# A change to a kernel

A Trainium2 kernel in raw Bass. Each change is traced through the code before it is run; then its result is given, and at the end why.

## The inputs

From the reference program:

~~~python
kernel_name = 'mk_flamingo_gated_d4_seqx_r8_6b99dd'
~~~

The reference program's inputs, by name, type and shape:

~~~text
x: float32 [8, 256, 128]
ctx_1024: float32 [8, 512, 128]
itok_BxS_8_8191: int32 [8, 256]
itok_BxS2_1_8191: int32 [8, 512]
mask_BxSxS2_if1: int32 [8, 256, 512]
mask_SxS2_bk0: bool [256, 512]
mask_BxS2_bk1: bool [8, 512]
g_xattn: float32 [4]
g_ffn: float32 [4]
L0_xattn_Wq: float32 [128, 128]
L0_xattn_bq: float32 [128]
L0_xattn_Wk: float32 [128, 128]
L0_xattn_bk: float32 [128]
L0_xattn_Wv: float32 [128, 128]
L0_xattn_bv: float32 [128]
L0_xattn_Wo: float32 [128, 128]
L0_xattn_bo: float32 [128]
L0_ffn_Wg: float32 [128, 8]
L0_ffn_W1: float32 [8, 128, 512]
L0_ffn_b1: float32 [8, 512]
L0_ffn_W2: float32 [8, 512, 128]
L0_ffn_b2: float32 [8, 128]
L1_xattn_w_query: float32 [128, 16, 64]
L1_xattn_b_query: float32 [16, 1, 64]
L1_xattn_w_value: float32 [128, 16, 64]
L1_xattn_b_value: float32 [16, 1, 64]
L1_xattn_w_key: float32 [128, 16, 64]
L1_xattn_b_key: float32 [16, 1, 64]
L1_xattn_w_projection: float32 [16, 128, 64]
L1_xattn_b_projection: float32 [1, 128]
L1_ffn_rhs: float32 [128, 128]
L2_xattn_W_q: float32 [128, 128]
L2_xattn_W_k: float32 [128, 128]
L2_xattn_W_v: float32 [128, 128]
L2_xattn_W_o: float32 [128, 128]
L2_ffn_router_W: float32 [128, 15]
L2_ffn_router_b: float32 [15]
L2_ffn_sW1: float32 [128, 128]
L2_ffn_sb1: float32 [128]
L2_ffn_sW2: float32 [128, 128]
L2_ffn_sb2: float32 [128]
L2_ffn_eW1: float32 [15, 128, 128]
L2_ffn_eb1: float32 [15, 128]
L2_ffn_eW2: float32 [15, 128, 128]
L2_ffn_eb2: float32 [15, 128]
L3_xattn_Wq: float32 [128, 128]
L3_xattn_bq: float32 [128]
L3_xattn_Wk: float32 [128, 128]
L3_xattn_bk: float32 [128]
L3_xattn_Wv: float32 [128, 128]
L3_xattn_bv: float32 [128]
L3_xattn_Wo: float32 [128, 128]
L3_xattn_bo: float32 [128]
L3_ffn_weight: float32 [128, 128]
L3_ffn_bias: float32 [128]
~~~

## The kernel

This version passes the check below. Parts that the changes do not touch are left out, as marked.

~~~python
from contextlib import ExitStack
import numpy as np
import concourse.bass as bass
from concourse import mybir
P = 128
B, S, S2, D = 8, 256, 512, 128
NTILE = B * S // P
QT = S // P
KT = S2 // P
CHUNK = 512
NCHUNK = B * S // CHUNK
HEADS = 16
# ... lines 13 to 22 left out
class Phase:
    used = []
    def __init__(self, nc, name):
        self.nc, self.name, self.stack = nc, name, ExitStack()
# ... lines 27 to 31 left out
    def sb(self, name, shape, dt=F32):
        return self.stack.enter_context(self.nc.sbuf_tensor(f"{self.name}_{name}", shape, dt))
    def ps(self, name, shape, dt=F32):
        return self.stack.enter_context(self.nc.psum_tensor(f"{self.name}_{name}", shape, dt))
    def sem(self, name):
        handle = self.nc.alloc_semaphore(f"{self.name}_{name}")
        Phase.used.append(handle)
        return handle
    @staticmethod
    def clear_used(nc):
        nc.clear_and_free_semaphores(Phase.used)
        nc.all_engine_barrier()
        Phase.used.clear()
    def block(self):
        return self.nc.Block(no_gpsimd_drain=True)
# ... lines 47 to 52 stand in the diff
        ones_done, cast_done = ph.sem("ones_done"), ph.sem("cast_done")
        raw_gates = ph.sb("raw_gates", [P, 8])
        res.qkv_in, res.ctx_in = ph.sem("qkv_in"), [ph.sem(f"ctx_in{i}") for i in range(CTX_LOADS)]
# ... lines 56 to 58 left out
        with ph.block() as block:
            @block.sync
            def _(sp):
                sp.dma_start(res.b_raw[:], io["b_rows"].unsqueeze(0)).then_inc(bias_in, 16)
# ... lines 63 to 68 left out
                for i in range(CTX_LOADS):
                    n = NTILE // CTX_LOADS
                    sp.dma_start(res.ctxT[:, n * i:n * i + n], io["ctxT"].rearrange("d (t n c) -> d t n c", n=P, c=2)[:, n * i:n * i + n]).then_inc(res.ctx_in[i], 16)
# ... lines 72 to 92 left out
            def _(dve):
                dve.memset(res.ones[:], 1.0).then_inc(ones_done, 1)
                dve.memset(res.onesb[:], 1.0).then_inc(ones_done, 1)
                dve.wait_ge(loaded, 16)
                dve.tensor_copy(res.identb[:], res.ident[:]).then_inc(cast_done, 1)
                dve.wait_ge(cast_done, 1)
                dve.wait_ge(ones_done, 2)
                for c in range(NCHUNK):
# ... lines 101 to 106 stand in the diff
        dve.bn_stats(res.stats[:, tile, :].rearrange("p o s -> p (o s)"), res.X[:, tile, :].rearrange("p o d -> p (o d)")).then_inc(stats_done, 1)
    dve.wait_ge(stats_done, base + n)
# ... lines 109 to 111 left out
def norm_phase(nc, io, res, name, transposed=True, router=None):
    with Phase(nc, name) as ph:
        std = ph.sb("std", [P, NTILE])
        r0 = ph.sb("r0", [P, NTILE])
        rr = ph.sb("rr", [P, NTILE])
# ... lines 117 to 122 stand in the diff
            @block.vector
            def _(dve):
# ... lines 125 to 151 left out
            def _(act):
                act.wait_ge(var_done, 1)
                act.activation(std[:], var_eps[:], ACT.Sqrt).then_inc(std_done, 1)
                if transposed:
                    for c in range(NCHUNK):
                        act.wait_ge(turned, c + 1)
                        act.copy(res.xnT[:, c * CHUNK:(c + 1) * CHUNK], psT[c % 2][:]).then_inc(copied, 1)
# ... lines 159 to 161 left out
                if router:
                    router.sync(sp)
# ... lines 164 to 169 stand in the diff
                        pe.wait_ge(xn_done, 3 * c + 3)
                        pe.wait_ge(xn_pool, c + 1)
# ... lines 172 to 180 left out
def store_phase(nc, io, res):
    with Phase(nc, "store") as ph:
        stored = ph.sem("stored")
        with ph.block() as block:
            @block.sync
            def _(sp):
                sp.dma_start(io["out"].rearrange("(t p) d -> p t d", p=P), res.X[:]).then_inc(stored, 16)
                sp.wait_ge(stored, 16)
# ... lines 189 to 191 left out
def layer0_attention(nc, io, res):
    scale = 1.0 / float(np.sqrt(L0_E))
    with Phase(nc, "a0") as ph:
        O = ph.sb("O", [P, NTILE, D])
        attend_layer0(nc, io, res, ph, O, scale)
        with Phase(nc, "a0o") as po:
            project_out(nc, io, res, po, O, "L0_WoT", "L0_bo", res.gates[:, 0:1], res.queue)
def attend_layer0(nc, io, res, outer, O, scale):
    n_chunks = B * S2 // CHUNK
    ctxT = res.ctxT
    LEAD = 4
    wide_scale = 1.0 / float(np.sqrt(WIDE_E))
# ... lines 204 to 210 stand in the diff
        m0 = [ph.sb(f"m0_{i}", full) for i in range(2)]
        sc = [ph.sb(f"sc_{i}", full) for i in range(2)]
# ... lines 213 to 217 left out
        osum = ph.sb("osum", [P, 2, rows])
# ... lines 219 to 225 stand in the diff
        minus_i = ph.sb("minus_i", [P, P], BF16)
        psF = ph.ps("psF", [P, 6 * rows])
        psS = ph.ps("psS", [P, 2 * rows])
        psV = ph.ps("psV", [P, 2 * rows])
        psP = [ph.ps(f"psP{i}", [P, CHUNK]) for i in range(2)]
        psK = ph.ps("psK", [P, CHUNK])
        m1 = ph.ps("m1", full)
        rec = m1[:, 0].rearrange("p h s -> p (h s)")[:, 0:rows]
        psR = psK[0:1, 0:D]
        qkv_made, qkv_out = ph.sem("qkv_made"), ph.sem("qkv_out")
# ... lines 236 to 248 stand in the diff
            return v.rearrange("p (o s h) -> p o h s", o=1, h=L0_HEADS).to_broadcast(full)
# ... lines 250 to 257 left out
        with ph.block() as block:
# ... lines 259 to 285 left out
            def _(sp):
                sp.dma_start(res.wq1[:], io["L1_wq"]).then_inc(w_in, 16)
                sp.dma_start(w1k[:], io["L1_wk"]).then_inc(w_in, 16)
                sp.dma_start(w1v[:], io["L1_wv"]).then_inc(w_in, 16)
# ... lines 290 to 297 left out
                with sp.Fori(0, n_chunks) as n:
                    one = bass.ds(n, 1)
                    for g in range(W_PAIRS // 2):
                        sp.wait_ge(wide_out, n_wide * n + 2 * g + 2)
                        sp.dma_start(res.wide_k[one, :, 2 * g:2 * g + 2].rearrange("o p a k -> (o p) a k"), k_stage[g][:]).then_inc(wk_stored[g], 16)
                    for l in range(2):
                        sp.wait_ge(k_cut[l], 3 * n + 3)
                        for part in range(3):
# ... lines 306 to 312 stand in the diff
            def _(pe):
                def wide(n, i):
                    m = n * n_wide + i
                    if m >= 2:
                        pe.wait_ge(wide_out, m - 1)
                    keys = ctxT[:, 2 * n:2 * n + 2].rearrange("d t n c -> d (t n c)")
                    if i < W_PAIRS:
                        pe.matmul(psP[m % 2][:], w1k[:, i * P:(i + 1) * P], keys, start=True, stop=True).then_inc(wide_made, 1)
                    else:
                        k, c = (i - W_PAIRS) // VC, (i - W_PAIRS) % VC
                        pe.matmul(psP[m % 2][:], keys[:, k * P:(k + 1) * P], w1v[:, c * CHUNK:(c + 1) * CHUNK], start=True, stop=True).then_inc(wide_made, 1)
                def keys_made(n, l):
# ... lines 325 to 328 left out
                    keys = ctxT[:, 2 * n:2 * n + 2].rearrange("d t n c -> d (t n c)")
# ... lines 330 to 411 left out
            def _(act):
# ... lines 413 to 415 left out
                def copy_qkv(t):
                    act.wait_ge(qkv_made, t + 1)
                    act.copy(first_of(t), psF[:]).then_inc(qkv_out, 1)
                def cut(n, l, part, first):
# ... lines 420 to 422 left out
                    act.copy(parts[l][:, part, :], psK[:]).then_inc(k_cut[l], 1)
                def wide_keys(n, g, first):
                    if not first:
                        act.wait_ge(wk_stored[g], 16 * n)
                    for p in range(2 * g, 2 * g + 2):
                        act.wait_ge(wide_made, n * n_wide + p + 1)
                        act.activation(k_stage[g][:, p % 2, :], psP[p % 2][:], ACT.Identity, bias=b1k[:, p:p + 1]).then_inc(wide_out, 1)
                def wide_values(n, k, first):
                    if not first:
                        act.wait_ge(wv_stored[k], 16 * n)
                    for c in range(VC):
                        i = W_PAIRS + k * VC + c
                        act.wait_ge(wide_made, n * n_wide + i + 1)
                        act.copy(v_stage[k][:, c * CHUNK:(c + 1) * CHUNK], psP[i % 2][:]).then_inc(wide_out, 1)
# ... lines 437 to 440 left out
                act.copy(res.bias_row1[:], psR).then_inc(row_out, 1)
                act.activation(res.q_bias[:], b1q[:], ACT.Identity, scale=wide_scale).then_inc(bias_out, 1)
                def pair(i, ahead, first=False):
# ... lines 444 to 454 left out
                    cut(i, 1, 2, first)
# ... lines 456 to 462 stand in the diff
                    pair(i, True)
# ... lines 464 to 468 left out
            def _(dve):
# ... lines 470 to 483 left out
                def back(t, b, first=False):
# ... lines 485 to 487 left out
                    dve.tensor_tensor(pv1[:], ex[b][:], spread_kv(psV[:]), ALU.mult).then_inc(pv1_done, 1)
# ... lines 489 to 496 left out
                    dve.tensor_tensor(O[:, bass.ds(t, 1), :].rearrange("p o (r e) -> p (o r) e", e=L0_E),
                                      osum[:].rearrange("p e r -> p r e"),
                                      rec.unsqueeze(2).to_broadcast([P, rows, L0_E]), ALU.mult).then_inc(norm_done, 1)
# ... lines 500 to 508 left out
def project_out(nc, io, res, ph, O, wo_name, bo_name, gate, constants):
    wo = ph.sb("wo", [P, D])
    bo = ph.sb("bo", [P, D])
    OT = [ph.sb(f"OT{i}", [P, CHUNK]) for i in range(2)]
    psT = [ph.ps(f"psT{i}", [P, CHUNK]) for i in range(2)]
# ... lines 514 to 529 stand in the diff
                if c >= 2:
                    pe.wait_ge(copied, c - 1)
# ... lines 532 to 536 left out
            for c in range(NCHUNK):
# ... lines 538 to 542 left out
                for k in range(4):
                    y = psY[c % 2][:, k * P:(k + 1) * P]
# ... lines 545 to 548 left out
        def _(act):
            for c in range(NCHUNK):
                act.wait_ge(turned, c + 1)
                if c >= 2:
                    act.wait_ge(projected, c - 1)
# ... lines 554 to 559 stand in the diff
                x = res.X[:, 4 * c:4 * c + 4, :].rearrange("p t d -> p (t d)")
                dve.scalar_tensor_tensor(x, psY[c % 2][:], gate, x, ALU.mult, ALU.add).then_inc(added, 1)
# ... lines 562 to 564 left out
L0_EXPERTS, L0_HIDDEN, L0_CAPACITY = 8, 512, 256
ROW_HALVES = L0_CAPACITY // P
class QueueConstants:
    def __init__(self, ph):
        self.wg, self.iota = ph.sb("wg", [P, L0_EXPERTS]), ph.sb("iota", [P, L0_EXPERTS])
        self.tri_f, self.tri = ph.sb("tri_f", [P, P]), ph.sb("tri", [P, P], BF16)
        self.lane, self.tile_no = ph.sb("lane", [P, 1]), ph.sb("tile_no", [P, NTILE])
        self.place_f, self.place = ph.sb("place_f", [P, L0_CAPACITY]), ph.sb("place", [P, L0_CAPACITY], BF16)
    def sync(self, sp, io, sem):
        sp.dma_start(self.wg[:], io["L0_Wg"]).then_inc(sem, 16)
        sp.dma_start(self.iota[:], io["c_iota"][0:L0_EXPERTS].partition_broadcast(P)).then_inc(sem, 16)
        sp.dma_start(self.tri_f[:], io["c_tri"]).then_inc(sem, 16)
        sp.dma_start(self.lane[:], io["c_lane"].unsqueeze(1)).then_inc(sem, 16)
        sp.dma_start(self.tile_no[:], io["c_iota"].partition_broadcast(P)).then_inc(sem, 16)
        sp.dma_start(self.place_f[:], io["c_place"].partition_broadcast(P)).then_inc(sem, 16)
        sp.wait_ge(sem, 96)
class Router:
    def __init__(self, ph, io, res, E, top_k, w_name, b_name, constants=None):
        self.constants = constants
        self.io, self.res, self.E, self.top_k, self.w_name, self.b_name = io, res, E, top_k, w_name, b_name
        self.wide = [P, NTILE, E]
        if constants:
            self.wg, self.iota = constants.wg, constants.iota
        else:
            self.wg, self.bg, self.iota = ph.sb("wg", [P, E]), ph.sb("bg", [P, E]), ph.sb("iota", [P, E])
        self.prob = ph.sb("prob", [P, NTILE, E])
        self.top, self.den, self.rec = ph.sb("top", [P, NTILE]), ph.sb("den", [P, NTILE]), ph.sb("rec", [P, NTILE])
        self.val, self.idx, self.idxf = ph.sb("val", [P, NTILE, 8]), ph.sb("idx", [P, NTILE, 8], U32), ph.sb("idxf", [P, NTILE, 8])
        self.onehot = ph.sb("onehot", [P, top_k, NTILE, E])
        self.psL = ph.ps("psL", [P, NTILE, E])
        self.w_in, self.logits, self.biased, self.topped, self.shifted, self.exped, self.summed, self.inverted, self.normed = (
            ph.sem(n) for n in ("router_in", "logits", "biased", "topped", "shifted", "exped", "summed", "inverted", "normed"))
        self.sorted_, self.indexed, self.floated, self.hot = (ph.sem(n) for n in ("sorted", "indexed", "floated", "hot"))
# ... lines 598 to 603 left out
    def sync(self, sp):
        io, E, w_name, b_name = self.io, self.E, self.w_name, self.b_name
        if self.constants:
            return
        sp.dma_start(self.wg[:], io[w_name]).then_inc(self.w_in, 16)
        sp.dma_start(self.iota[:], io["c_iota"][0:E].partition_broadcast(P)).then_inc(self.w_in, 16)
        if b_name:
            sp.dma_start(self.bg[:], io[b_name].partition_broadcast(P)).then_inc(self.w_in, 16)
    def scalar(self, act):
        act.wait_ge(self.shifted, 1)
        act.activation(self.prob[:], self.prob[:], ACT.Exp).then_inc(self.exped, 1)
    def vector(self, dve):
# ... lines 616 to 619 left out
        if b_name:
            dve.tensor_tensor(self.prob[:], self.psL[:], self.bg[:].unsqueeze(1).to_broadcast(wide), ALU.add).then_inc(self.biased, 1)
# ... lines 622 to 626 left out
        dve.tensor_tensor(self.prob[:], self.prob[:], self.top[:].unsqueeze(2).to_broadcast(wide), ALU.subtract).then_inc(self.shifted, 1)
# ... lines 628 to 632 left out
        dve.tensor_tensor(self.prob[:], self.prob[:], self.rec[:].unsqueeze(2).to_broadcast(wide), ALU.mult).then_inc(self.normed, 1)
# ... lines 634 to 641 left out
        dve.wait_ge(self.floated, 1)
        for k in range(top_k):
# ... lines 644 to 654 stand in the diff
        with Phase(nc, "f0r") as ph:
            router = Router(ph, io, res, E, 2, "L0_Wg", None, res.queue)
            norm_phase(nc, io, res, "n1", router=router)
            queue_up(nc, io, res, ph, router, xn_dram, y_dram, weight, token, target)
        queued_experts(nc, io, res, xn_dram, y_dram, weight, token, target)
def queue_up(nc, io, res, ph, router, xn_dram, y_dram, weight, token, target):
    E, capacity = L0_EXPERTS, L0_CAPACITY
# ... lines 662 to 668 stand in the diff
    psC = [ph.ps(f"psC{k}", wide) for k in range(2)]
    psT = ph.ps("psT", [P, E])
    psTab = ph.ps("psTab", [3 * E, capacity])
    psI = ph.ps("psI", [P, ROW_HALVES, 3 * E])
# ... lines 673 to 675 left out
    parts = ph.sb("parts", [P, 2, NTILE, 3, E], BF16)
    hot = ph.sb("hot", [P, 2, NTILE, capacity], BF16)
# ... lines 678 to 705 stand in the diff
            last.then_inc(counted, 1)
            for k in range(2):
                pe.matmul(psC[k][:], queue.tri[:], chose[:, k], start=True, stop=False, skip_group_check=True)
                for t in range(NTILE - 1):
                    last = pe.matmul(psC[k][:, t + 1:, :], res.onesb[:], chose[:, k, t:t + 1, :].to_broadcast([P, NTILE - 1 - t, E]),
# ... lines 711 to 720 left out
            for half in range(ROW_HALVES):
                last = pe.transpose(psI[:, half, :], table[:, half * P:(half + 1) * P], res.ident[0:3 * E, 0:3 * E])
# ... lines 723 to 729 stand in the diff
                    pool.tensor_scalar(row_no[:, half, e:e + 1], queue.lane[:], float(2 * N_TOKENS + e * capacity + half * P + 2 * P), None,
# ... lines 731 to 733 left out
            for k in range(2):
                pool.tensor_tensor(parts[:, k, :, 0, :], onehot[:, k], tile_one[:].unsqueeze(2).to_broadcast(wide), ALU.mult).then_inc(parts_made, 1)
                pool.tensor_tensor(parts[:, k, :, 1, :], onehot[:, k], queue.lane[:].unsqueeze(2).to_broadcast(wide), ALU.mult).then_inc(parts_made, 1)
                pool.tensor_scalar(parts[:, k, :, 2, :], onehot[:, k], float(k), None, ALU.mult).then_inc(parts_made, 1)
        @block.vector
        def _(dve):
# ... lines 740 to 752 left out
            for k in range(2):
# ... lines 754 to 757 left out
                else:
                    dve.tensor_tensor(count[:, 1], psC[1][:], first[:].unsqueeze(1).to_broadcast(wide), ALU.add).then_inc(step, 1)
# ... lines 760 to 775 left out
            dve.wait_ge(rows_named, 1 + E * ROW_HALVES)
# ... lines 777 to 793 left out
def queued_experts(nc, io, res, xn_dram, y_dram, weight, token, target):
    E, H = L0_EXPERTS, L0_HIDDEN
    HC = H // P
    C = L0_CAPACITY
    AHEAD = 4
    with Phase(nc, "f0e") as ph:
# ... lines 800 to 803 left out
        xg = ph.sb("xg", [P, E, ROW_HALVES, D])
        xgT = [ph.sb(f"xgT{i}", [P, C]) for i in range(2)]
        hT = [ph.sb(f"hT{i}", [P, HC, C]) for i in range(2)]
        y = ph.sb("y", [P, E, ROW_HALVES, D])
# ... lines 808 to 818 stand in the diff
            def _(sp):
# ... lines 820 to 823 left out
                    sp.dma_start(b2[b][0:1, :], io["L0_b2"][e:e + 1]).then_inc(w_in[b], 16)
# ... lines 825 to 833 stand in the diff
                    sp.dma_start(yg[:, 4 * c:4 * c + 4].rearrange("p t k d -> p t (k d)"),
                                 rows.rearrange("(t p k) d -> p t (k d)", p=P, k=2)).then_inc(y_in[c], 16)
            @block.gpsimd
            def _(pool):
                def gather(e):
                    for r in range(ROW_HALVES):
# ... lines 840 to 843 left out
                for e in range(E):
                    pool.wait_ge(y_copied, e + 1)
                    for r in range(ROW_HALVES):
                        pool.indirect_dma_start(out=y_dram, out_offset=bass.IndirectOffsetOnAxis(ap=target[:, r, e:e + 1], axis=0),
# ... lines 848 to 851 left out
            def _(pe):
                def turn(e):
                    pe.wait_ge(x_in[e], 16 * ROW_HALVES)
                    if e >= 2:
                        pe.wait_ge(x_copied, e - 1)
# ... lines 857 to 862 stand in the diff
                    if e + 1 < E:
# ... lines 864 to 866 left out
                    for k in range(HC):
# ... lines 868 to 873 stand in the diff
                        pe.matmul(psY[b][:, r, :], res.ones[:], b2[b][:], start=True, stop=False)
                        for k in range(HC):
                            pe.wait_ge(acted, e * HC + k + 1)
                            last = pe.matmul(psY[b][:, r, :], hT[b][:, k, r * P:(r + 1) * P], w2[b][:, k, :], start=False, stop=(k == HC - 1))
# ... lines 878 to 883 stand in the diff
                    if e >= 2:
                        act.wait_ge(made, e - 1)
# ... lines 886 to 894 left out
            def _(dve):
# ... lines 896 to 900 left out
                for b in range(2):
                    dve.memset(b2[b][:], 0.0).then_inc(zeroed, 1)
                copy_x(0)
                for e in range(E):
# ... lines 905 to 911 stand in the diff
                        dve.scalar_tensor_tensor(res.X[:, t, :], yg[:, t, 0, :], weight[:, 0, t:t + 1], res.X[:, t, :],
# ... lines 913 to 920 left out
class SharedRouter(Router):
    def __init__(self, ph, io, res, combine):
        super().__init__(ph, io, res, 15, 3, "L2_router_W", "L2_router_b")
        self.combine = combine
        self.mask = ph.sb("mask", [P, NTILE, 15])
        self.shared_done, self.step = ph.sem("shared_done"), ph.sem("route_step")
    def shared(self, dve):
        dve.tensor_copy(self.combine[:, 0, :], self.res.gates[:, 6:7].to_broadcast([P, NTILE])).then_inc(self.shared_done, 1)
# ... lines 929 to 940 left out
class DenseRouter(SharedRouter):
    def __init__(self, ph, io, res, combine):
        super().__init__(ph, io, res, combine)
        E = L2_EXPERTS
        self.w1, self.w2 = ph.sb("w1", [P, E, D]), ph.sb("w2", [P, E, D])
        self.b1, self.b2 = ph.sb("b1", [P, E]), ph.sb("b2", [E, D])
        self.weights_in = [ph.sem(f"weights_in{g}") for g in range(L2_LOADS)]
    def sync(self, sp):
        super().sync(sp)
        io, n = self.io, L2_EXPERTS // L2_LOADS
        sp.dma_start(self.b1[:], io["L2_b1"]).then_inc(self.weights_in[0], 16)
        sp.dma_start(self.b2[:], io["L2_b2"]).then_inc(self.weights_in[0], 16)
        for g in range(L2_LOADS):
            some = slice(n * g, n * g + n)
            sp.dma_start(self.w1[:, some, :], io["L2_W1"][some].rearrange("e d h -> d e h")).then_inc(self.weights_in[g], 16)
            sp.dma_start(self.w2[:, some, :], io["L2_W2"][some].rearrange("e h d -> h e d")).then_inc(self.weights_in[g], 16)
def layer2_experts(nc, io, res):
    E = L2_EXPERTS
    LEAD, H_RING, B2_TURN = 3, 3, 6
    with Phase(nc, "f2") as outer:
# ... lines 961 to 963 left out
        with Phase(nc, "f2e") as ph:
# ... lines 965 to 970 left out
            psY = [ph.ps(f"psY{i}", [P, 4, D]) for i in range(2)]
            psB = ph.ps("psB", [P, 4, D])
            hidden, acted, made, added = (ph.sem(n) for n in ("hidden", "acted", "made", "added"))
            c_turned, c_copied, b2_made, b2_added = (ph.sem(n) for n in ("c_turned", "c_copied", "b2_made", "b2_added"))
            with ph.block() as block:
                @block.tensor
                def _(pe):
                    def hide(e, c):
# ... lines 979 to 983 left out
                        pe.matmul(psH[n % H_RING][:], w1[:, e, :], res.xnT[:, c * CHUNK:(c + 1) * CHUNK], start=True, stop=True).then_inc(hidden, 1)
                    def give(e, c):
# ... lines 986 to 992 left out
                        last.then_inc(made, 1)
# ... lines 994 to 1020 left out
                def _(act):
                    def hide(e):
                        if e == 0:
                            act.wait_ge(weights_in[0], 64)
                        for c in range(NCHUNK):
                            n = e * NCHUNK + c
                            if e > LEAD:
                                act.wait_ge(made, (e - LEAD - 1) * NCHUNK + c + 1)
                            act.wait_ge(hidden, n + 1)
                            act.activation(hT[e % (LEAD + 1)][:, c * CHUNK:(c + 1) * CHUNK], psH[n % H_RING][:], ACT.Relu, bias=b1[:, e:e + 1]).then_inc(acted, 1)
                            if e == B2_TURN + LEAD:
                                act.wait_ge(c_turned, c + 1)
                                act.copy(cT[:, 4 * c:4 * c + 4, :], psB[0:E]).then_inc(c_copied, 1)
# ... lines 1034 to 1037 left out
                def _(dve):
                    router.shared(dve)
                    router.vector(dve)
                    for e in range(E):
                        for c in range(NCHUNK):
                            m = e * NCHUNK + c
                            dve.wait_ge(made, m + 1)
# ... lines 1045 to 1062 left out
HEAD_E = D // HEADS
PAIRS = HEADS // 2
# ... lines 1065 to 1074 left out
HALF = HEADS // 2
class LayerTwo:
    name, weights, keys, q_bias = "a2", "L2", 0, False
    scale = 1.0 / float(np.sqrt(HEAD_E))
    gate, sink, slopes = 2, 1.0, True
class LayerThree:
    name, weights, keys, q_bias = "a3", "L3", 1, True
# ... lines 1082 to 1085 left out
class NarrowBuffers:
    def __init__(self, nc, ph):
        self.k_op = [ph.sb(f"k_op{i}", [P, PAIRS, S2], BF16) for i in range(RING)]
        self.q_op = [ph.sb(f"q_op{i}", [P, PAIRS, S], BF16) for i in range(RING)]
        self.values = [ph.sb(f"values{i}", [P, KT, HEADS, V_COLS]) for i in range(RING)]
        self.wq, self.wv, self.wo = ([ph.sb(f"{n}{i}", [P, D]) for i in range(2)] for n in ("wq", "wv", "wo"))
        self.bq, self.bv, self.bo = ph.sb("bq", [P, 1]), ph.sb("bv", [P, 1]), ph.sb("bo", [1, D])
        self.pos_scr = nc.dram_tensor("pos_parts", [B, 3, S2], BF16).ap()
# ... lines 1094 to 1107 left out
class NarrowConstants:
    def __init__(self, ph, nb, keys):
        self.nb = nb
        self.slopes, self.slopes_b = ph.sb("slopes", [9, HEADS, S]), ph.sb("slopes_b", [9, HEADS, S], BF16)
        self.pos = ph.sb("pos", [B, S2], I32)
        self.posf, self.posr = ph.sb("posf", [B, S2]), ph.sb("posr", [B, S2])
        self.pos_parts = ph.sb("pos_parts", [B, 3, S2], BF16)
        self.const_in, self.filled, self.ones_set = (ph.sem(n) for n in ("const_in", "filled", "ones_set"))
        self.slopes_cut, self.pos_cut, self.placed, self.weights_in = (ph.sem(n) for n in ("slopes_cut", "pos_cut", "placed", "weights_in"))
        self.keys, self.ones_made, nb.first_keys = keys, ph.sem("ones_made"), ph.sem("first_keys")
    def sync(self, sp, io):
        nb = self.nb
        sp.dma_start(self.pos[:], io["key_pos"]).then_inc(self.const_in, 16)
        sp.dma_start(self.slopes[:], io["c_slopes"]).then_inc(self.const_in, 16)
        for i, w in enumerate(("L2", "L3")):
            for tile, name in ((nb.wq, "_WqT"), (nb.wv, "_WvT"), (nb.wo, "_WoT")):
                sp.dma_start(tile[i][:], io[w + name]).then_inc(self.weights_in, 16)
        sp.dma_start(nb.bq[:], io["L3_bq"].unsqueeze(1)).then_inc(self.weights_in, 16)
        sp.dma_start(nb.bv[:], io["L3_bv"].unsqueeze(1)).then_inc(self.weights_in, 16)
        sp.dma_start(nb.bo[:], io["L3_bo"].unsqueeze(0)).then_inc(self.weights_in, 16)
        sp.wait_ge(self.pos_cut, 5)
        sp.dma_start(nb.pos_scr, self.pos_parts[:]).then_inc(self.placed, 16)
        sp.wait_ge(self.slopes_cut, 1)
        for r in range(RING):
            for j in range(2):
                at = j * GROUP_ROWS + HEAD_ROWS
                sp.dma_start(nb.q_op[r][at:at + 9], self.slopes_b[:, j * PAIRS:(j + 1) * PAIRS, :]).then_inc(self.placed, 16)
        sp.wait_ge(self.ones_made, 1)
        nb.load_keys(sp, self.keys, 0, 0, nb.first_keys)
        sp.wait_ge(self.placed, 16 * (2 * RING + 1))
        nb.load_positions(sp, 0, 0, nb.first_keys)
        sp.wait_ge(self.weights_in, 16 * 9)
    def scalar(self, act):
        act.wait_ge(self.const_in, 32)
        act.copy(self.slopes_b[:], self.slopes[:]).then_inc(self.slopes_cut, 1)
        act.wait_ge(self.slopes_cut, 1)
# ... lines 1144 to 1174 left out
class MaskConstants:
    def __init__(self, ph, nb, io, keys):
        self.nb, self.io = nb, io
        self.tri_i, self.triT_i = ph.sb("tri_i", [P, QT, S2], U8), ph.sb("triT_i", [P, KT, S], U8)
        self.padT_i, self.pad_i = ph.sb("padT_i", [P, B, KT], U8), ph.sb("pad_i", [P, B, S2], U8)
        self.mask_in, self.mask_done = ph.sem("mask_in"), ph.sem("mask_done")
        self.keys, nb.first_keys = keys, ph.sem("first_keys")
    def gpsimd(self, pool):
        nb, io = self.nb, self.io
# ... lines 1184 to 1197 left out
def narrow_attention(nc, io, res, cfg):
    rows = HEAD_ROWS + (9 if cfg.slopes else 0)
    with Phase(nc, cfg.name) as ph:
# ... lines 1201 to 1260 left out
        with ph.block() as block:
# ... lines 1262 to 1335 left out
            def _(pe):
# ... lines 1337 to 1403 left out
                def step(v, r, turn, inner=False):
                    take_max, take_exp, finish = inner or v < B, inner or v >= 1, inner or v >= 2
# ... lines 1406 to 1460 left out
            def _(act):
# ... lines 1462 to 1479 left out
                def step(v, r, turn, inner=False):
                    take_max, take_exp, finish = inner or v < B, inner or v >= 1, inner or v >= 2
# ... lines 1482 to 1500 left out
            def _(dve):
# ... lines 1502 to 1550 left out
                def step(v, r, turn, inner=False):
                    take_max, take_exp, finish = inner or v < B, inner or v >= 1, inner or v >= 2
# ... lines 1553 to 1580 left out
WIDE_E = 64
WIDE_V = HEADS * WIDE_E
W_PAIRS = HEADS // 2
VC = WIDE_V // CHUNK
def layer1_attention(nc, io, res):
# ... lines 1586 to 1589 left out
    with Phase(nc, "a1") as ph:
# ... lines 1591 to 1609 left out
        psQ, psT, psY = psX[:, 0:S], psX[0:HALF * QT, S:S + P], psX[:, S:2 * S]
        k_in, v_in = ([ph.sem(f"{n}{i}") for i in range(2)] for n in ("k_in", "v_in"))
        part_in, part_cast = [ph.sem(f"part_in{i}") for i in range(K_RING)], ph.sem("part_cast")
        zeroed, q_made, q_cast = ph.sem("zeroed"), ph.sem("q_made"), ph.sem("q_cast")
# ... lines 1614 to 1642 left out
        with ph.block() as block:
# ... lines 1644 to 1708 left out
            def _(pe):
# ... lines 1710 to 1764 left out
                def step(v, r, turn, inner=False):
                    take_max, take_exp, finish = inner or v < B, inner or v >= 1, inner or v >= 2
# ... lines 1767 to 1814 left out
            def _(act):
# ... lines 1816 to 1830 left out
                def step(v, r, turn, inner=False):
                    take_max, take_exp, finish = inner or v < B, inner or v >= 1, inner or v >= 2
# ... lines 1833 to 1857 left out
            def _(dve):
# ... lines 1859 to 1877 left out
                def step(v, r, turn, inner=False):
                    take_max, take_exp, finish = inner or v < B, inner or v >= 1, inner or v >= 2
# ... lines 1880 to 1910 left out
def layer1_int8(nc, io, res):
    with Phase(nc, "q1") as ph:
# ... lines 1913 to 1925 left out
        psY = [ph.ps(f"psY{i}", [P, 4, D]) for i in range(2)]
        w_in, step, w_turned, w_copied = (ph.sem(n) for n in ("w_in", "step", "w_turned", "w_copied"))
        x_step, w_rounded, stats_done, aggr_done = (ph.sem(n) for n in ("x_step", "w_rounded", "stats_done", "aggr_done"))
        rounded, turned, copied, made, scaled, added = (ph.sem(n) for n in ("rounded", "turned", "copied", "made", "scaled", "added"))
        with ph.block() as block:
# ... lines 1931 to 1938 left out
            def _(dve):
# ... lines 1940 to 1970 left out
                for c in range(NCHUNK):
                    dve.wait_ge(made, c + 1)
# ... lines 1973 to 1984 left out
            def _(pe):
# ... lines 1986 to 1997 left out
                for c in range(NCHUNK):
# ... lines 1999 to 2006 left out
                    last.then_inc(made, 1)
            @block.scalar
            def _(act):
                for c in range(NCHUNK):
                    act.wait_ge(turned, c + 1)
                    act.copy(xq[:, c * CHUNK:(c + 1) * CHUNK], psT[c % 2][:]).then_inc(copied, 1)
                ahead.scalar(act)
def layer3_ternary(nc, io, res):
    with Phase(nc, "q3") as ph:
# ... lines 2016 to 2028 left out
        psY = [ph.ps(f"psY{i}", [P, 4, D]) for i in range(2)]
        w_in, step, x_reduced, x_turned, x_topped, w_reduced, w_summed = (
            ph.sem(n) for n in ("w_in", "step", "x_reduced", "x_turned", "x_topped", "w_reduced", "w_summed"))
        rounded, ternary, turned, copied, made, scaled, added = (
            ph.sem(n) for n in ("rounded", "ternary", "turned", "copied", "made", "scaled", "added"))
        with ph.block() as block:
# ... lines 2035 to 2039 left out
            def _(dve):
# ... lines 2041 to 2063 left out
                for c in range(NCHUNK):
                    dve.wait_ge(made, c + 1)
# ... lines 2066 to 2073 left out
            def _(pe):
# ... lines 2075 to 2088 left out
                for c in range(NCHUNK):
# ... lines 2090 to 2095 left out
                    last.then_inc(made, 1)
            @block.scalar
            def _(act):
                for c in range(NCHUNK):
                    act.wait_ge(turned, c + 1)
                    act.copy(xq[:, c * CHUNK:(c + 1) * CHUNK], psT[c % 2][:]).then_inc(copied, 1)
# ... lines 2102 to 2142 left out
def build(nc, io):
    res = Resident()
    with Phase(nc, "res") as ph:
        res.X = ph.sb("X", [P, NTILE, D])
        res.xn = ph.sb("xn", [P, NTILE, D])
        res.xnT = ph.sb("xnT", [P, NTILE * P])
        res.stats, res.mv = ph.sb("stats", [P, NTILE, 6]), ph.sb("mv", [P, NTILE, 2])
        res.gates = ph.sb("gates", [P, 8])
        res.ident = ph.sb("ident", [P, P])
        res.identb = ph.sb("identb", [P, P], BF16)
        res.ones = ph.sb("ones", [P, P])
        res.onesb = ph.sb("onesb", [P, P], BF16)
        with Phase(nc, "ahead") as pa:
            res.wq1 = pa.sb("wq1", [P, WIDE_V])
            res.q_bias = pa.sb("q_bias", [P, W_PAIRS])
            res.wo1 = pa.sb("wo1", [P, W_PAIRS, D])
            res.bias_row1 = pa.sb("bias_row1", [1, D])
            res.keys = [nc.dram_tensor(f"keys{i}", [B, 2, 3, HEAD_E, PAIRS, S2], BF16).ap() for i in (2, 3)]
# ... lines 2161 to 2175 stand in the diff
        with Phase(nc, "narrow") as pn:
# ... lines 2177 to 2181 left out
            Phase.clear_used(nc)
            with Phase(nc, "masks") as pm:
# ... lines 2184 to 2194 left out
    io = {
        "x": a["x"].reshape(B * S, D),
        "ctxT": np.ascontiguousarray(a["ctx_1024"].reshape(B * S2, D).T),
        "g_xattn": a["g_xattn"], "g_ffn": a["g_ffn"],
        "c_ident": np.eye(P, dtype=np.float32),
    }
# ... lines 2201 to 2209 left out
        io[name] = io[name].reshape(D, PAIRS, 2, HEAD_E).transpose(0, 2, 3, 1).reshape(D, D)
    for name in ("L3_bq", "L3_bk"):
        io[name] = io[name].reshape(PAIRS, 2, HEAD_E).transpose(1, 2, 0).reshape(D)
# ... lines 2213 to 2219 left out
    io = {n: nc.dram_tensor(f"in_{n}", v.shape, mybir.dt.from_np(v.dtype), kind="ExternalInput").ap() for n, v in arrays.items()}
# ... lines 2221 to 2224 left out
~~~

## The check

Each version is built for the chip and then run in the instruction-level simulator with its race detector on. The run must end, and the outputs must be finite and agree with the reference within bounds. A version can fail by a data race, a semaphore race, a deadlock, NaN or inf, wrong values, a read of memory that it has not written, or a refusal by the build. The simulator fills memory that was never written with NaN and refuses most reads of bytes that still belong to an earlier tile.

## Change 1, to the kernel above

~~~diff
--- before.py
+++ after.py
@@ -47,6 +47,7 @@
 class Resident:
     pass
 CTX_LOADS = 4
+IDLE_MATMULS = 36
 def load_phase(nc, io, res):
     with Phase(nc, "load") as ph:
         loaded, gates_in, gates_done = ph.sem("loaded"), ph.sem("gates_in"), ph.sem("gates_done")
@@ -101,6 +102,9 @@
                     dve.wait_ge(x_in[c], 16)
                     tile_stats(dve, res, 4 * c, 4, 4 * c, stats_done, aggr_done)
                 dve.wait_ge(aggr_done, NTILE)
+def keep_busy(pe, res, bank, n):
+    for _ in range(n):
+        pe.matmul(bank, res.identb[:], res.onesb[:], start=True, stop=True)
 def tile_stats(dve, res, t, n, base, stats_done, aggr_done):
     for k in range(n):
         tile = bass.ds(t + k, 1)
@@ -117,6 +121,7 @@
         rstd = ph.sb("rstd", [P, NTILE])
         var_eps = ph.sb("var_eps", [P, NTILE])
         psT = [ph.ps(f"psT{i}", [P, CHUNK]) for i in range(2)]
+        psI = ph.ps("psI", [P, P])
         var_done, std_done, newton = ph.sem("var_done"), ph.sem("std_done"), ph.sem("newton")
         xn_done, xn_pool, turned, copied = ph.sem("xn_done"), ph.sem("xn_pool"), ph.sem("turned"), ph.sem("copied")
         with ph.block() as block:
@@ -164,6 +169,7 @@
             @block.tensor
             def _(pe):
                 if transposed:
+                    keep_busy(pe, res, psI[:], IDLE_MATMULS)
                     for c in range(NCHUNK):
                         if c >= 2:
                             pe.wait_ge(copied, c - 1)
@@ -204,7 +210,7 @@
     full = [P, L0_GROUPS, L0_HEADS, L0_KEYS]
     rows = L0_GROUPS * L0_HEADS
     k_stage = [outer.sb(f"k_stage{i}", [P, 2, S2]) for i in range(4)]
-    v_stage = [outer.sb(f"v_stage{i}", [P, WIDE_V]) for i in range(KT)]
+    v_stage = [outer.sb(f"v_stage{i}", [P, WIDE_V]) for i in range(KT - 1)]
     parts = [outer.sb(f"parts{i}", [P, 3, CHUNK], BF16) for i in range(2)]
     with Phase(nc, "a0a") as ph:
         first = ph.sb("first", [P, NTILE, 6 * rows])
@@ -219,7 +225,7 @@
         m0_done, m1_done, add_done, max_done = (ph.sem(n) for n in ("m0_done", "m1_done", "add_done", "max_done"))
         sub_done, exp_done, pv0_done, pv1_done = (ph.sem(n) for n in ("sub_done", "exp_done", "pv0_done", "pv1_done"))
         den_done, rec_done, osum_done, norm_done = (ph.sem(n) for n in ("den_done", "rec_done", "osum_done", "norm_done"))
-        w1k, w1v = ph.sb("w1k", [P, WIDE_V]), ph.sb("w1v", [P, WIDE_V])
+        w1k, w1v = ph.sb("w1k", [P, WIDE_V]), res.w1v
         b1q, b1k = ph.sb("b1q", [P, W_PAIRS]), ph.sb("b1k", [P, W_PAIRS])
         b1v, b1p = ph.sb("b1v", [P, W_PAIRS]), ph.sb("b1p", [1, D])
         wk = [ph.sb(f"wk{i}", [P, D]) for i in range(2)]
@@ -236,13 +242,13 @@
         second_made, v_second_made = ph.sem("second_made"), ph.sem("v_second_made")
         w_in, row_made, row_out, bias_out = ph.sem("w_in"), ph.sem("row_made"), ph.sem("row_out"), ph.sem("bias_out")
         wide_made, wide_out = ph.sem("wide_made"), ph.sem("wide_out")
-        wk_stored, wv_stored = [ph.sem(f"wk_stored{i}") for i in range(4)], [ph.sem(f"wv_stored{i}") for i in range(KT)]
+        wk_stored, wv_stored = [ph.sem(f"wk_stored{i}") for i in range(4)], [ph.sem(f"wv_stored{i}") for i in range(KT - 1)]
         minus_done = ph.sem("minus_done")
         k_made, k_cut = [ph.sem(f"k_made{i}") for i in range(2)], [ph.sem(f"k_cut{i}") for i in range(2)]
         k_stored = [ph.sem(f"k_stored{i}") for i in range(2)]
         res.stores = [(s, 96) for s in k_stored] + [(s, 16) for s in wk_stored + wv_stored]
         n_w = 10
-        n_wide = W_PAIRS + KT * VC
+        n_wide = W_PAIRS + (KT - 1) * VC
         def spread_q(v):
             return v.rearrange("p (l h o) -> p l h o", h=L0_HEADS, o=1).to_broadcast(full)
         def spread_kv(v):
@@ -306,7 +312,7 @@
                             for j in range(2):
                                 sp.dma_start(res.keys[l][one, j, part].rearrange("o e t k -> (o e t) k"),
                                              parts[l][j * GROUP_ROWS:(j + 1) * GROUP_ROWS, part, :]).then_inc(k_stored[l], 16)
-                    for k in range(KT):
+                    for k in range(KT - 1):
                         sp.wait_ge(wide_out, n_wide * n + W_PAIRS + VC * (k + 1))
                         sp.dma_start(res.wide_v[one, :, k].rearrange("o p c -> (o p) c"), v_stage[k][:]).then_inc(wv_stored[k], 16)
             @block.tensor
@@ -456,7 +462,7 @@
                     wide_values(i, 1, first)
                     if ahead:
                         copy_qkv(2 * i + LEAD + 1)
-                    for k in range(2, KT):
+                    for k in range(2, KT - 1):
                         wide_values(i, k, first)
                 pair(0, True, True)
                 with act.Fori(1, n_chunks - LEAD // 2) as i:
@@ -514,16 +520,20 @@
     psY = [ph.ps(f"psY{i}", [P, CHUNK]) for i in range(2)]
     w_in, turned, copied, projected, added = (ph.sem(n) for n in ("w_in", "turned", "copied", "projected", "added"))
     stats_done, aggr_done, zeroed = ph.sem("stats_done"), ph.sem("aggr_done"), ph.sem("zeroed")
-    constants_in = ph.sem("constants_in")
+    constants_in, y_zeroed = ph.sem("constants_in"), ph.sem("y_zeroed")
+    zeros = ph.sb("zeros", [P, 2 * D])
     with ph.block() as block:
         @block.sync
         def _(sp):
             sp.dma_start(wo[:], io[wo_name]).then_inc(w_in, 16)
-            sp.wait_ge(zeroed, 1)
+            sp.wait_ge(zeroed, 2)
             sp.dma_start(bo[0:1, :], io[bo_name].unsqueeze(0)).then_inc(w_in, 16)
             for sem, count in res.stores:
                 sp.wait_ge(sem, count * (B * S2 // CHUNK))
+            sp.dma_start(res.y_dram[0:2 * NTILE * P].rearrange("(p n k) d -> p n (k d)", p=P, k=2),
+                         zeros[:].unsqueeze(1).to_broadcast([P, NTILE, 2 * D])).then_inc(y_zeroed, 16)
             constants.sync(sp, io, constants_in)
+            sp.wait_ge(y_zeroed, 16)
         @block.tensor
         def _(pe):
             def turn(c):
@@ -554,6 +564,7 @@
                 act.copy(OT[c % 2][:], psT[c % 2][:]).then_inc(copied, 1)
         @block.vector
         def _(dve):
+            dve.memset(zeros[:], 0.0).then_inc(zeroed, 1)
             dve.memset(bo[:], 0.0).then_inc(zeroed, 1)
             for c in range(NCHUNK):
                 dve.wait_ge(projected, c + 1)
@@ -644,11 +655,37 @@
             dve.tensor_tensor(self.onehot[:, k], self.iota[:].unsqueeze(1).to_broadcast(wide),
                               self.idxf[:, :, k:k + 1].to_broadcast(wide), ALU.is_equal).then_inc(self.hot, 1)
         dve.wait_ge(self.hot, top_k)
+class LateValues:
+    def __init__(self, ph, res, chunks, banks=None):
+        self.res, self.chunks = res, chunks
+        self.stage = [ph.sb(f"late{j}", [P, WIDE_V]) for j in range(len(chunks))]
+        self.ps = banks or [ph.ps(f"psV{i}", [P, CHUNK]) for i in range(2)]
+        self.made, self.out, self.stored = ph.sem("late_made"), ph.sem("late_out"), ph.sem("late_stored")
+    def tensor(self, pe):
+        for j, n in enumerate(self.chunks):
+            keys = self.res.ctxT[:, 2 * n:2 * n + 2].rearrange("d t n c -> d (t n c)")[:, (KT - 1) * P:KT * P]
+            for c in range(VC):
+                m = VC * j + c
+                if m >= 2:
+                    pe.wait_ge(self.out, m - 1)
+                pe.matmul(self.ps[m % 2][:], keys, self.res.w1v[:, c * CHUNK:(c + 1) * CHUNK], start=True, stop=True).then_inc(self.made, 1)
+    def scalar(self, act):
+        for j in range(len(self.chunks)):
+            for c in range(VC):
+                m = VC * j + c
+                act.wait_ge(self.made, m + 1)
+                act.copy(self.stage[j][:, c * CHUNK:(c + 1) * CHUNK], self.ps[m % 2][:]).then_inc(self.out, 1)
+    def sync(self, sp):
+        for j, n in enumerate(self.chunks):
+            sp.wait_ge(self.out, VC * (j + 1))
+            sp.dma_start(self.res.wide_v[n, :, KT - 1], self.stage[j][:]).then_inc(self.stored, 16)
+    def finish(self, sp):
+        sp.wait_ge(self.stored, 16 * len(self.chunks))
 def layer0_experts(nc, io, res):
     E = L0_EXPERTS
     with Phase(nc, "f0") as outer:
         xn_dram = nc.dram_tensor("f0_xn", [NTILE * P, D], F32).ap()
-        y_dram = nc.dram_tensor("f0_y", [2 * NTILE * P + E * L0_CAPACITY, D], F32).ap()
+        y_dram = res.y_dram
         weight = outer.sb("weight", [P, 2, NTILE])
         token = outer.sb("token", [P, ROW_HALVES, E], I32)
         target = outer.sb("target", [P, ROW_HALVES, E], I32)
@@ -662,7 +699,6 @@
     wide, flat = [P, NTILE, E], [P, 2, NTILE]
     N_TOKENS = NTILE * P
     queue, onehot, val, idxf = res.queue, router.onehot, router.val, router.idxf
-    zeros = ph.sb("zeros", [P, 2 * D])
     tile_one = ph.sb("tile_one", [P, NTILE])
     row_no = ph.sb("row_no", [P, ROW_HALVES, E])
     chose = ph.sb("chose", [P, 2, NTILE, E], BF16)
@@ -678,28 +714,29 @@
     table = ph.sb("table", [3 * E, capacity])
     tile_rows, lane_rows = ph.sb("tile_rows", [P, ROW_HALVES, E]), ph.sb("lane_rows", [P, ROW_HALVES, E])
     empty, away = ph.sb("empty", [P, ROW_HALVES, E]), ph.sb("away", [P, ROW_HALVES, E])
-    xn_out, y_zeroed, zero_made = ph.sem("xn_out"), ph.sem("y_zeroed"), ph.sem("zero_made")
+    xn_out = ph.sem("xn_out")
     counted, step, parts_made, hot_made = ph.sem("counted"), ph.sem("step"), ph.sem("parts_made"), ph.sem("hot_made")
     tabled, table_out, table_turned = ph.sem("tabled"), ph.sem("table_out"), ph.sem("table_turned")
     iota_cast, row_made, ones_cast, rows_named = ph.sem("iota_cast"), ph.sem("row_made"), ph.sem("ones_cast"), ph.sem("rows_named")
+    late = LateValues(ph, res, range(B // 2))
     with ph.block() as block:
         @block.sync
         def _(sp):
             sp.dma_start(xn_dram.rearrange("(t p) d -> p t d", p=P), res.xn[:]).then_inc(xn_out, 16)
-            sp.wait_ge(zero_made, 1)
-            sp.dma_start(y_dram[0:2 * N_TOKENS].rearrange("(p n k) d -> p n (k d)", p=P, k=2),
-                         zeros[:].unsqueeze(1).to_broadcast([P, NTILE, 2 * D])).then_inc(y_zeroed, 16)
+            late.sync(sp)
             sp.wait_ge(xn_out, 16)
-            sp.wait_ge(y_zeroed, 16)
+            late.finish(sp)
         @block.scalar
         def _(act):
             act.copy(queue.tri[:], queue.tri_f[:]).then_inc(ones_cast, 1)
             act.copy(queue.place[:], queue.place_f[:]).then_inc(iota_cast, 1)
             router.scalar(act)
+            late.scalar(act)
             act.wait_ge(router.hot, 2)
             act.copy(chose[:], onehot[:]).then_inc(ones_cast, 1)
         @block.tensor
         def _(pe):
+            late.tensor(pe)
             pe.wait_ge(ones_cast, 2)
             for t in range(NTILE):
                 last = pe.matmul(psT[:], res.onesb[:], chose[:, 0, t, :], start=(t == 0), stop=(t == NTILE - 1))
@@ -723,7 +760,6 @@
             last.then_inc(table_turned, 1)
         @block.gpsimd
         def _(pool):
-            pool.memset(zeros[:], 0.0).then_inc(zero_made, 1)
             pool.tensor_scalar(tile_one[:], queue.tile_no[:], 1.0, None, ALU.add).then_inc(rows_named, 1)
             for e in range(E):
                 for half in range(ROW_HALVES):
@@ -808,11 +844,13 @@
         yg = ph.sb("yg", [P, NTILE, 2, D])
         psT = [ph.ps(f"psT{i}", [P, C]) for i in range(2)]
         psH = [ph.ps(f"psH{i}", [P, C]) for i in range(4)]
-        psY = [ph.ps(f"psY{i}", [P, ROW_HALVES, D]) for i in range(2)]
+        banks = [ph.ps(f"psY{i}", [P, CHUNK]) for i in range(2)]
+        psY = [bank[:, 0:ROW_HALVES * D].rearrange("p (r d) -> p r d", d=D) for bank in banks]
         w_in, x_in = [ph.sem(f"w_in{i}") for i in range(2)], [ph.sem(f"x_in{e}") for e in range(E)]
         turned, x_copied, hidden, acted = ph.sem("turned"), ph.sem("x_copied"), ph.sem("hidden"), ph.sem("acted")
         made, y_copied, scattered = ph.sem("made"), ph.sem("y_copied"), ph.sem("scattered")
         y_in = [ph.sem(f"y_in{c}") for c in range(NCHUNK)]
+        late = LateValues(ph, res, range(B // 2, B), banks)
         weighted, added, zeroed, stats_done, aggr_done = ph.sem("weighted"), ph.sem("added"), ph.sem("zeroed"), ph.sem("stats_done"), ph.sem("aggr_done")
         with ph.block() as block:
             @block.sync
@@ -825,9 +863,11 @@
                 sp.wait_ge(zeroed, 2)
                 load(0, 0)
                 load(1, 1)
+                late.sync(sp)
                 for e in range(2, E):
                     sp.wait_ge(made, e - 1)
                     load(e, e % 2)
+                late.finish(sp)
                 sp.wait_ge(scattered, 16 * ROW_HALVES * E)
                 for c in range(NCHUNK):
                     rows = y_dram[2 * c * CHUNK:2 * (c + 1) * CHUNK]
@@ -857,6 +897,8 @@
                     for r in range(ROW_HALVES):
                         last = pe.transpose(psT[e % 2][:, r * P:(r + 1) * P], xg[:, e, r, :], res.ident[:])
                     last.then_inc(turned, 1)
+                late.tensor(pe)
+                keep_busy(pe, res, psY[1][:, 0, :], IDLE_MATMULS)
                 turn(0)
                 for e in range(E):
                     b = e % 2
@@ -868,6 +910,8 @@
                         if e > 0:
                             pe.wait_ge(acted, (e - 1) * HC + k + 1)
                         pe.matmul(psH[k][:], w1[b][:, k * P:(k + 1) * P], xgT[b][:], start=True, stop=True).then_inc(hidden, 1)
+                    if e == 0:
+                        pe.wait_ge(late.out, VC * len(late.chunks))
                     if e >= 2:
                         pe.wait_ge(y_copied, e - 1)
                     for r in range(ROW_HALVES):
@@ -878,6 +922,7 @@
                     last.then_inc(made, 1)
             @block.scalar
             def _(act):
+                late.scalar(act)
                 for e in range(E):
                     b = e % 2
                     act.wait_ge(w_in[b], 64 * (e // 2 + 1))
@@ -905,7 +950,7 @@
                     if e + 1 < E:
                         copy_x(e + 1)
                     dve.wait_ge(made, e + 1)
-                    dve.tensor_copy(y[:, e], psY[e % 2][:]).then_inc(y_copied, 1)
+                    dve.tensor_copy(y[:, e], psY[e % 2]).then_inc(y_copied, 1)
                 for c in range(NCHUNK):
                     dve.wait_ge(y_in[c], 16)
                     for t in range(4 * c, 4 * c + 4):
@@ -2161,15 +2206,16 @@
             res.wide_k = nc.dram_tensor("wide_k", [B, P, W_PAIRS, S2], F32).ap()
             res.wide_v = nc.dram_tensor("wide_v", [B, P, KT, WIDE_V], F32).ap()
             res.queue = QueueConstants(pa)
+            res.y_dram = nc.dram_tensor("f0_y", [2 * NTILE * P + L0_EXPERTS * L0_CAPACITY, D], F32).ap()
             with Phase(nc, "l0") as pl:
-                res.ctxT = pl.sb("ctxT", [P, NTILE, P, 2])
+                res.ctxT, res.w1v = pl.sb("ctxT", [P, NTILE, P, 2]), pl.sb("w1v", [P, WIDE_V])
                 res.w_qkv, res.b_parts = pl.sb("w_qkv", [P, 3 * D]), pl.sb("b_parts", [3, 6 * D], BF16)
                 res.b_raw, res.b_cut = pl.sb("b_raw", [1, 6 * D]), pl.sb("b_cut", [1, 3, 6 * D], BF16)
                 load_phase(nc, io, res)
                 norm_phase(nc, io, res, "n0")
                 layer0_attention(nc, io, res)
-            Phase.clear_used(nc)
-            layer0_experts(nc, io, res)
+                Phase.clear_used(nc)
+                layer0_experts(nc, io, res)
             norm_phase(nc, io, res, "n2")
             layer1_attention(nc, io, res)
         Phase.clear_used(nc)
~~~

### Trace

1. The diff, hunk by hunk.
- `IDLE_MATMULS = 36` and `keep_busy`: PE matmuls of `res.identb` by `res.onesb` into a given bank, with no waits and no increments.
- `norm_phase`: new PSUM tensor `psI` [128,128], and `keep_busy` into it before the transposes.
- `attend_layer0`: `v_stage`, `wv_stored`, the SP store loop and the ACT loop drop from KT=4 to 3. `n_wide` goes from 16 to 14. `w1v` becomes `res.w1v`.
- `project_out`: `zeros`, `y_zeroed`, a second `zeroed` increment, and the zero store to `res.y_dram`.
- `LateValues`: stages, two banks, semaphores `made`, `out`, `stored`.
- `queue_up`: the zeroing leaves; `late` for chunks 0..3 enters.
- `queued_experts`: `banks` [128,512] x2, `psY` as views of them, `late` for chunks 4..7 on those banks, `keep_busy` into `psY[1][:, 0, :]`, and one PE wait on `late.out` at e == 0.
- `build`: `y_dram` and `w1v` are hoisted; `clear_used` and `layer0_experts` move inside phase `l0`.

2. `keep_busy` in `norm_phase`. Are the operands written? `load_phase` has `dve.memset(res.onesb[:], 1.0)` and `tensor_copy(res.identb[:], ...)`, and DVE waits `cast_done` and `ones_done` inside that earlier block. Both operands are bf16 in SBUF and the output is 512 bytes of PSUM. No other engine touches `psI`. With `psL` live in n1 the banks are 1 + 2 + 1 = 4 of 8. Nothing collides.

3. Layer-0 wide counting. VC = 1024/512 = 2, so n_wide = 8 + 3*2 = 14. PE picks `psP[m % 2]` with m = 14n + i, and ACT picks `psP[i % 2]`. Since 14n is even the parities agree for n = 0, 4 and 7. The SP wait for the last k=2 is 14n + 8 + 6 = 14n + 14, exactly one chunk's total. The PE call sites of `wide` are left out, so their ranges are not judged.

4. `project_out`. DVE increments `zeroed` twice (zeros, then bo), and SP waits for 2 before loading `bo` and reading `zeros`. The store maps 4096 rows as 128 x 16 x 2, matching [128,16,256]. SP ends with `sp.wait_ge(y_zeroed, 16)`, so the scatters of a later block find the rows zeroed.

5. `build`. Does `clear_used` now wipe something still awaited? `LateValues` allocates its semaphores after the clear, and printed f0 code waits on none of the older ones. `ctxT` (16 KiB) and `w1v` (4 KiB) now stay live through the experts. In f0e, `xg` 8, `y` 8, `hT` 8, `yg` 16 and `late` 16 KiB are the large ones beside the residents, far under about 208 KiB.

6. `LateValues` in `queue_up`, chunks 0..3, m = 0..7. The key slice is columns 384:512 of 512, which is k = 3, the one removed. PE for m=2 waits `out >= 1` (copy 0 of bank 0 finished); m=5 waits 4 (copy 3); m=7 waits 6 (copy 5, bank 1). ACT waits `made >= m + 1`. SP stores chunk j after `out >= 2(j+1)` and finishes at 64. Inside the class, the reuse of each bank is closed.

7. Could `queue_up` deadlock? PE blocks at m=2 until ACT reaches `late.scalar`, after `router.scalar` has waited on `shifted` from DVE. The printed PE stream of this block opens with `late.tensor(pe)`; no logits are produced there. ACT then serves late, waits `hot`, and copies `chose`, which releases PE's `ones_cast` wait of 2. No cycle shows. The printed PSUM tensors are psL 1, psC 2, psT 1, psTab 1, psI 1, psV 2, eight banks.

8. `queued_experts`: `banks` 2 + `psT` 2 + `psH` 4 make eight banks. `late` receives `banks`, so `self.ps[1]` is the very bank behind `psY[1]`. What stands between the late values' last use of that bank and the next PE write to it? The PE order is `late.tensor(pe)`, then `keep_busy(pe, res, psY[1][:, 0, :], IDLE_MATMULS)`, then `turn(0)`.

9. By hand, at the end of `late.tensor`: m=6 waits `out >= 5` and writes bank 0. m=7 waits `out >= 6` and writes bank 1, raising `made` to 8. At that point only copies 0..5 are known complete; copies 6 (bank 0) and 7 (bank 1) are outstanding. The next PE instruction is a `keep_busy` matmul with no wait, writing columns 0:128 of bank 1, 36 times.

10. ACT meanwhile executes `act.wait_ge(self.made, m + 1)` with 8, then `act.copy(self.stage[3][:, 512:1024], self.ps[1][:])`, reading all 512 columns of bank 1. Its only order is after matmul 7. Nothing orders it against the 36 matmuls that follow on PE.

11. Does a later line close it? `pe.wait_ge(late.out, VC * len(late.chunks))`, value 8, is the fitting wait, but it stands in the e == 0 trip after the `hidden` matmuls, and so after `keep_busy`. It protects only the ordinary `psY` writes. `turn(0)`'s wait on `x_in` also comes after. PE program order does not hold back for ACT.

12. The consequence: the PSUM page of the Trainium skill says a TensorE write and a ScalarE read of one bank and quadrant at once are a collision that the hardware does not arbitrate, and that the reader mostly gets wrong data. Columns 0:128 can also be replaced by the all-ones product (identity times ones), which would land in `wide_v[7, :, 3]`, columns 512:640.

13. The rest of f0e. ACT's `late.scalar` comes first and depends only on PE; SP's `late.sync` depends only on ACT, after both first loads are issued. No hang. The `psY[e % 2]` view keeps the shape [128,2,128] for the DVE copy.

14. Weighing: the unordered pair in steps 9 to 11 exists on every schedule, since no semaphore links copy 7 to the `keep_busy` writes. A race detector should meet it before values are compared, and wrong values would be only its consequence. The forecast is a data race on bank 1 in `queued_experts`.

Verdict before the run: it fails with a data race (chance of passing: 4 in 100).

### Result

The version failed with a data race.

~~~text
PsumBankConflict: PSUM bank conflict (core 0): Activation READ(f0e_psY1) and the earlier PE WRITE(f0e_psY1) both use PSUM bank 7, partitions 0-31, and nothing orders them: the earlier instruction is PE instruction #625 and engine Activation is only synchronized with PE instructions through #603.
Prior Instruction I-2389 :  PE Matmult out=[dt.float32@f0e_psY1_set:[[512, 128], [1, 128]]] in=[dt.bfloat16@res_onesb_set:[[128, 128], [1, 128]], dt.bfloat16@res_identb_set:[[128, 128], [1, 128]]] start_tensor_calc=True stop_tensor_calc=True tile_size=(128, 128) tile_position=(0, 0) 
Current Instruction I-2678 : ACT TensorCopy wait:S[f0e_late_made]>=8 out=[dt.float32@f0e_late3_set+512:[[1024, 128], [1, 512]]] in=[dt.float32@f0e_psY1_set:[[512, 128], [1, 512]]]  update:S[f0e_late_out]++1
~~~

## Trying a fix

Steps 9 to 11 found it: I-2678 waits made >= 8, so it is copy 7, reading f0e_psY1; PE #625 (I-2389) is a `keep_busy` write, beyond #603, the last PE instruction that Activation is synchronized with. The repair puts the wait for eight `late.out` increments before `keep_busy`.

~~~diff
--- before.py
+++ after.py
@@ -899,4 +899,5 @@
                     last.then_inc(turned, 1)
                 late.tensor(pe)
+                pe.wait_ge(late.out, VC * len(late.chunks))
                 keep_busy(pe, res, psY[1][:, 0, :], IDLE_MATMULS)
                 turn(0)
@@ -911,6 +912,4 @@
                             pe.wait_ge(acted, (e - 1) * HC + k + 1)
                         pe.matmul(psH[k][:], w1[b][:, k * P:(k + 1) * P], xgT[b][:], start=True, stop=True).then_inc(hidden, 1)
-                    if e == 0:
-                        pe.wait_ge(late.out, VC * len(late.chunks))
                     if e >= 2:
                         pe.wait_ge(y_copied, e - 1)
~~~

Four chunks times VC = 2 give exactly eight increments, and the eighth follows copy 7, so both late banks are read before any `keep_busy` or expert write. ACT's late copies come first in its block and need only PE's eight late matmuls, already issued, so no deadlock arises. The removed wait repeated the same count later. No space is added. What remains is a second fault after this point, perhaps in left-out lines. Chance of passing: 88 in 100.

The patched version passed the check.

The pass confirms that the simulator's check finds no unordered pair left; the patched version was not run on a chip. The patch cures the fault and keeps all 36 filler matmuls. It gives up an overlap: the fillers, `turn(0)` and the e == 0 `hidden` matmuls now also stand behind the last late copies. A bank of `psH`, idle at that point, could take the fillers with the wait left in its old place, so moving the wait need not be the only repair, but that was not tried.

## Why change 1 failed

The deciding rule is in the Trainium skill's PSUM page: a TensorE write and a ScalarE read of one bank and quadrant need an order. By that page, an overlap in time raises `PSUM_COLLISION` on a chip and the read mostly returns wrong data. Before the change the printed ACT lines have no copy out of `psY`, though some ACT lines of that block are left out: DVE read it, and `pe.wait_ge(y_copied, e - 1)` held back each reuse of a bank.

The trace in hindsight. The forecast was right, and steps 9 to 11 decided it. Step 12's landing place, `wide_v[7, :, 3]` columns 512:640, follows from chunk 7 and c = 1, though no run shows the values. Step 3 left the PE call sites of `wide` open, and steps 5 and 7 judged space, banks and deadlock partly beside left-out lines; the patched version keeps all of those and passes the simulator's check. The trace named no second fault, and the runs showed none.

To carry over. When matmuls, fillers included, are added to a PSUM bank and quadrant that another engine still drains, check that a wait, or a chain of waits, orders the drain's last access there before the first added write; a wait placed after that write, or one for an earlier copy, does not order it.
